# Transposes moved off the matrix engine to a DRAM block shuffle plus VectorE transpose, with pools, layer-norm, softmax and step order reworked

A Trainium2 kernel in Tile, reviewed for correctness before it was run.

## The reference

~~~python
import numpy as np
import jax
import jax.numpy as jnp
def _softmax(x, axis=-1):
    return jax.nn.softmax(x, axis=axis)
def _gelu(x):
    return jax.nn.gelu(x, approximate=True)
def _silu(x):
    return jax.nn.silu(x)
def _sigmoid(x):
    return jax.nn.sigmoid(x)
def _layernorm(x, axis=-1, eps=1e-5):
    m = jnp.mean(x, axis=axis, keepdims=True)
    v = jnp.var(x, axis=axis, keepdims=True)
    return (x - m) / jnp.sqrt(v + eps)
def _scatter_add(tgt, idx, src, axis=0):
    return tgt.at[idx].add(src)
def _segment_sum(src, seg, n):
    return jax.ops.segment_sum(src, seg, n)
kernel_name = 'mk_adj_preln_d2_adj_512_15693a'
def setup_inputs(seed: int = 0):
    np.random.seed(seed)
    _w = jnp.asarray
    def _rec_inputs():
        import jax
        import jax.numpy as jnp
        _gk = jax.random.key(seed)
        x = 7.22e-05 + 1 * jax.random.normal(jax.random.fold_in(_gk, 1), (128, 128, 512), jnp.float32)
        _w = (1.0 + jnp.arange(128, dtype=jnp.float32)) ** -0.5
        _w = _w / _w.mean()
        _pij = jnp.clip(0.125 * _w[:, None] * _w[None, :], 0.0, 1.0)
        _a = jax.random.uniform(jax.random.fold_in(_gk, 2), (128, 128)) < _pij
        _af = _a.astype(jnp.float32)
        adj = _af
        return x, adj
    x, adj = _rec_inputs()
    def _L0_gnn_setup():
        import jax, jax.numpy as jnp
        import numpy as np
        B, N, D = (8, 2048, 512)
        key = jax.random.key(seed)
        k1, k2, k3, k4, k5 = jax.random.split(key, 5)
        neuron_states = jax.random.normal(k1, (B, N, D), dtype=jnp.float32)
        adjacency = jax.random.randint(k2, (N, N), 0, 2).astype(jnp.float32)
        scale = 1.0 / np.sqrt(D)
        Wq = jax.random.normal(k3, (D, D), dtype=jnp.float32) * scale
        Wk = jax.random.normal(k4, (D, D), dtype=jnp.float32) * scale
        Wv = jax.random.normal(k5, (D, D), dtype=jnp.float32) * scale
        return {'neuron_states': neuron_states, 'adjacency': adjacency, 'Wq': Wq, 'Wk': Wk, 'Wv': Wv}
    _L0_gnn_all = _L0_gnn_setup()
    _L0_gnn_in = {k: v for k, v in _L0_gnn_all.items() if k in ('Wq', 'Wk', 'Wv', )}
    del _L0_gnn_all
    def _L1_gnn_setup():
        import jax, jax.numpy as jnp
        import numpy as np
        B, N, D = (4, 2048, 512)
        H, HD = (8, 64)
        key = jax.random.key(seed)
        ks = jax.random.split(key, 6)
        x = jax.random.normal(ks[0], (B, N, D), dtype=jnp.float32)
        adj = (jax.random.uniform(ks[1], (N, N)) < 0.1).astype(jnp.float32)
        adj = jnp.maximum(adj, jnp.eye(N, dtype=jnp.float32))
        s = 0.02
        Wq = jax.random.normal(ks[2], (D, H * HD), dtype=jnp.float32) * s
        Wk = jax.random.normal(ks[3], (D, H * HD), dtype=jnp.float32) * s
        Wv = jax.random.normal(ks[4], (D, H * HD), dtype=jnp.float32) * s
        bq = jnp.zeros((H * HD,), dtype=jnp.float32)
        bk = jnp.zeros((H * HD,), dtype=jnp.float32)
        bv = jnp.zeros((H * HD,), dtype=jnp.float32)
        return {'x': x, 'adj': adj, 'Wq': Wq, 'bq': bq, 'Wk': Wk, 'bk': bk, 'Wv': Wv, 'bv': bv}
    _L1_gnn_all = _L1_gnn_setup()
    _L1_gnn_in = {k: v for k, v in _L1_gnn_all.items() if k in ('Wq', 'bq', 'Wk', 'bk', 'Wv', 'bv', )}
    del _L1_gnn_all
    return {
        "x": x,
        "adj": adj,
        "L0_gnn_Wq": _L0_gnn_in["Wq"],
        "L0_gnn_Wk": _L0_gnn_in["Wk"],
        "L0_gnn_Wv": _L0_gnn_in["Wv"],
        "L1_gnn_Wq": _L1_gnn_in["Wq"],
        "L1_gnn_bq": _L1_gnn_in["bq"],
        "L1_gnn_Wk": _L1_gnn_in["Wk"],
        "L1_gnn_bk": _L1_gnn_in["bk"],
        "L1_gnn_Wv": _L1_gnn_in["Wv"],
        "L1_gnn_bv": _L1_gnn_in["bv"],
    }
def reference(x, adj, L0_gnn_Wq, L0_gnn_Wk, L0_gnn_Wv, L1_gnn_Wq, L1_gnn_bq, L1_gnn_Wk, L1_gnn_bk, L1_gnn_Wv, L1_gnn_bv):
    import jax
    import jax.numpy as jnp
    def _L0_gnn_ref(neuron_states, adjacency, Wq, Wk, Wv):
        import jax, jax.numpy as jnp
        import numpy as np
        B, N, D = (8, 2048, 512)
        q = jnp.einsum('bnd,ed->bne', neuron_states, Wq)
        k = jnp.einsum('bnd,ed->bne', neuron_states, Wk)
        v = jnp.einsum('bnd,ed->bne', neuron_states, Wv)
        rel = jnp.einsum('bnd,bmd->bnm', q, k)
        rel = adjacency.T[None, :, :] * rel
        rel = rel / jnp.linalg.norm(rel, axis=2, keepdims=True)
        return jnp.einsum('bnm,bmd->bnd', rel, v)
    def _L1_gnn_ref(x, adj, Wq, bq, Wk, bk, Wv, bv):
        import jax, jax.numpy as jnp
        import numpy as np
        B, N, D = (4, 2048, 512)
        H, HD = (8, 64)
        b, n, _ = x.shape
        q = (x @ Wq + bq).reshape(b, n, H, HD)
        k = (x @ Wk + bk).reshape(b, n, H, HD)
        v = (x @ Wv + bv).reshape(b, n, H, HD)
        scores = jnp.einsum('bihd,bjhd->bhij', q, k) / jnp.sqrt(jnp.float32(HD))
        mask = jnp.where(adj == 0, jnp.float32(-1000000000.0), jnp.float32(0.0))
        scores = scores + mask[None, None, :, :]
        weights = jax.nn.softmax(scores, axis=-1)
        out = jnp.einsum('bhij,bjhd->bihd', weights, v)
        return out.reshape(b, n, H * HD)
    h = jnp.maximum(_layernorm(x, axis=-1), 0.0)
    x = x + _L0_gnn_ref(h, adj, L0_gnn_Wq, L0_gnn_Wk, L0_gnn_Wv)
    h = jnp.maximum(_layernorm(x, axis=-1), 0.0)
    x = x + _L1_gnn_ref(h, adj, L1_gnn_Wq, L1_gnn_bq, L1_gnn_Wk, L1_gnn_bk, L1_gnn_Wv, L1_gnn_bv)
    return x
_drawn_inputs = setup_inputs
def setup_inputs(seed=0):
    import zlib
    import numpy as np
    out = dict(_drawn_inputs(seed))
    spreads = {'L1_gnn_bq': (0.0, 0.8), 'L1_gnn_bk': (0.0, 0.8), 'L1_gnn_bv': (0.0, 0.1)}
    factors = {'L1_gnn_Wq': 8.0, 'L1_gnn_Wk': 8.0}
    for name, (base, spread) in spreads.items():
        noise = np.random.default_rng([zlib.crc32(name.encode()), seed]).standard_normal(out[name].shape)
        drawn = base * np.exp(spread * noise) if base else spread * noise
        out[name] = jnp.asarray(drawn.astype(out[name].dtype))
    for name, factor in factors.items():
        out[name] = (out[name] * factor).astype(out[name].dtype)
    return out
~~~

## The kernel before

This version passed the check below.

~~~python
from contextlib import ExitStack
import concourse.bass as bass
import concourse.tile as tile
from concourse import mybir
from concourse.bass import ts
from concourse.masks import make_identity
from concourse._compat import with_exitstack
F32 = mybir.dt.float32
AF = mybir.ActivationFunctionType
ALU = mybir.AluOpType
AX = mybir.AxisListType
P = 128
G = 4
EPS = 1e-5
NEG = -1.0e9
@with_exitstack
def kernel_body(
    ctx: ExitStack,
    tc: tile.TileContext,
    x: bass.AP,
    adj: bass.AP,
    wq0: bass.AP,
    wk0: bass.AP,
    wv0: bass.AP,
    wq1: bass.AP,
    bq1: bass.AP,
    wk1: bass.AP,
    bk1: bass.AP,
    wv1: bass.AP,
    bv1: bass.AP,
    out: bass.AP,
):
    nc = tc.nc
    B, N, D = x.shape
    assert N == P and B % G == 0
    KD = D // P
    H, HD = 8, 64
    NH = KD
    NG = B // G
    HF = D // 2
    PSUM = bass.MemoryType.PSUM
    const = ctx.enter_context(tc.tile_pool(name="const", bufs=1))
    xpool = ctx.enter_context(tc.tile_pool(name="xpool", bufs=10))
    hpool = ctx.enter_context(tc.tile_pool(name="hpool", bufs=1))
    ppool = ctx.enter_context(tc.tile_pool(name="ppool", bufs=1))
    rpool = ctx.enter_context(tc.tile_pool(name="rpool", bufs=4))
    zpool = ctx.enter_context(tc.tile_pool(name="zpool", bufs=3))
    wpool = ctx.enter_context(tc.tile_pool(name="wpool", bufs=3))
    work = ctx.enter_context(tc.tile_pool(name="work", bufs=2))
    small = ctx.enter_context(tc.tile_pool(name="small", bufs=8))
    ps_mm = ctx.enter_context(tc.tile_pool(name="ps_mm", bufs=3, space=PSUM))
    ps_t = ctx.enter_context(tc.tile_pool(name="ps_t", bufs=2, space=PSUM))
    ps_s = ctx.enter_context(tc.tile_pool(name="ps_s", bufs=1, space=PSUM))
    ps_o = ctx.enter_context(tc.tile_pool(name="ps_o", bufs=1, space=PSUM))
    x_tiles = {}
    def load(g: int):
        for b in range(G):
            xb = xpool.tile([P, D], F32, tag="xb", name=f"xb_{g}_{b}")
            nc.sync.dma_start(xb, x[g * G + b])
            x_tiles[g, b] = xb
    load(0)
    ident = const.tile([P, P], F32, tag="ident", name="ident")
    make_identity(nc, ident)
    ones = const.tile([P, 1], F32, tag="ones", name="ones")
    nc.vector.memset(ones, 1.0)
    mhalf = const.tile([P, G], F32, tag="mhalf", name="mhalf")
    nc.vector.memset(mhalf, -0.5)
    W11, W21, W22, T1, T2, T3, T4N = range(7)
    wc = {
        n: const.tile([P, 7, 2, HF], F32, tag=f"wc_{n}", name=f"wc_{n}") for n in ("a", "v0", "q", "k", "v1")
    }
    def sums(n: str, w12, eng):
        c = wc[n]
        eng.tensor_tensor(c[:, T1], w12, c[:, W11], ALU.subtract)
        eng.tensor_tensor(c[:, T2], c[:, W22], c[:, T1], ALU.subtract)
        eng.tensor_tensor(c[:, T3], c[:, W22], w12, ALU.subtract)
        eng.tensor_tensor(c[:, T4N], c[:, W21], c[:, T2], ALU.subtract)
    raw = {}
    for name, w, tag in (("q", wq0, "pq"), ("k", wk0, "pk"), ("v", wv0, "pv0")):
        t = ppool.tile([P, KD, D], F32, tag=tag, name=f"raw_{name}")
        nc.scalar.dma_start(t, w.rearrange("(k p) d -> p k d", p=P))
        raw[name] = t
    adj_sb = const.tile([P, P], F32, tag="adj", name="adj_sb")
    nc.scalar.dma_start(adj_sb, adj)
    w12 = {}
    for name, w in (("q", wq1), ("k", wk1), ("v1", wv1)):
        wr = w.rearrange("(k p) d -> p k d", p=P)
        nc.scalar.dma_start(wc[name][:, W11 : W21 + 1].rearrange("p h k d -> p (h k) d"), wr[:, :, 0:HF])
        nc.scalar.dma_start(wc[name][:, W22], wr[:, 2:4, HF:D])
        w12[name] = rpool.tile([P, 2, HF], F32, tag="r", name=f"w12_{name}")
        nc.scalar.dma_start(w12[name], wr[:, 0:2, HF:D])
    bq_sb = const.tile([P, NH], F32, tag="bq", name="bq_sb")
    nc.gpsimd.dma_start(bq_sb, bq1.rearrange("(e p) -> p e", p=P))
    bk_sb = const.tile([P, NH], F32, tag="bk", name="bk_sb")
    nc.gpsimd.dma_start(bk_sb, bk1.rearrange("(e p) -> p e", p=P))
    bv_sb = const.tile([P, H * HD], F32, tag="bv", name="bv_sb")
    nc.gpsimd.dma_start(bv_sb, bv1.partition_broadcast(P))
    mask = const.tile([P, P], F32, tag="mask", name="mask")
    nc.vector.tensor_scalar(mask, adj_sb, 0.0, NEG, ALU.is_equal, ALU.mult)
    def place(n: str, m: int, ps, w12, copy):
        copy(wc[n][:, W11 if m < 2 else W21, m % 2, :], ps[:, 0:HF])
        copy(w12[:, m, :] if m < 2 else wc[n][:, W22, m % 2, :], ps[:, HF:D])
    a12 = zpool.tile([P, 2, HF], F32, tag="z", name="a12")
    for m in range(KD):
        pa = ps_mm.tile([P, D], F32, tag="mm", name=f"pa_{m}")
        for k in range(KD):
            nc.tensor.matmul(
                pa, lhsT=raw["q"][:, k, ts(m, P)], rhs=raw["k"][:, k, :],
                start=(k == 0), stop=(k == KD - 1),
            )
        place("a", m, pa, a12, nc.vector.tensor_copy)
    sums("a", a12, nc.vector)
    v12 = zpool.tile([P, 2, HF], F32, tag="z", name="v12")
    for m in range(KD):
        pt = ps_t.tile([P, KD, P], F32, tag="tp", name=f"pwv_{m}")
        for k in range(KD):
            nc.tensor.transpose(pt[:, k, :], raw["v"][:, k, ts(m, P)], ident)
        place("v0", m, pt.rearrange("p k e -> p (k e)"), v12, nc.scalar.copy)
    sums("v0", v12, nc.gpsimd)
    SC = HD**-0.5
    nc.gpsimd.tensor_scalar(wc["q"][:, 0:3], wc["q"][:, 0:3], SC, None, ALU.mult)
    nc.gpsimd.tensor_scalar(w12["q"], w12["q"], SC, None, ALU.mult)
    nc.gpsimd.tensor_scalar(bq_sb, bq_sb, SC, None, ALU.mult)
    for n in ("q", "k", "v1"):
        sums(n, w12[n], nc.gpsimd)
    EN = mybir.EngineType
    class Product:
        def __init__(self, layer, n: str, dest, turned: bool, bias=None, name: str = ""):
            self.h, self.c, self.dest, self.turned = layer, wc[n], dest, turned
            self.bias, self.name, self.ps, self.r = bias, name, {}, {}
        def quarter(self, i, j):
            if self.turned:
                return self.dest[:, 2 * j : 2 * j + 2, i * HF : (i + 1) * HF]
            return self.dest[:, 2 * i : 2 * i + 2, j * HF : (j + 1) * HF]
        def mm(self, bank: str, w: int, xs, first: bool):
            if first:
                self.ps[bank] = ps_mm.tile([P, 2, HF], F32, tag="mm", name=f"{self.name}_{bank}")
            ps = self.ps[bank]
            for m in range(2):
                for k in range(2):
                    ws, xk = self.c[:, w, k, :], xs[:, k, :]
                    lhsT, rhs = (ws[:, ts(m, P)], xk) if self.turned else (xk[:, ts(m, P)], ws)
                    nc.tensor.matmul(
                        ps[:, m, :], lhsT=lhsT, rhs=rhs,
                        start=first and m == 0 and k == 0, stop=k == 1, skip_group_check=True,
                    )
            return ps
        def copy(self, to, ps, j):
            if self.bias is None:
                nc.scalar.copy(to, ps)
            elif self.turned:
                for m in range(2):
                    nc.scalar.activation(
                        to[:, m, :], ps[:, m, :], AF.Identity,
                        bias=self.bias[:, 2 * j + m : 2 * j + m + 1],
                    )
            else:
                row = self.bias[:, j * HF : (j + 1) * HF]
                nc.vector.tensor_tensor(to, ps, row[:, None, :].to_broadcast([P, 2, HF]), ALU.add)
        def keep(self, key: str, ps, j):
            self.r[key] = rpool.tile([P, 2, HF], F32, tag="r", name=f"{self.name}_{key}")
            self.copy(self.r[key], ps, j)
        def add(self, i, j, ps, key: str):
            nc.vector.tensor_tensor(self.quarter(i, j), ps, self.r.pop(key), ALU.add)
        def P1(self):
            self.keep("r1", self.mm("x", W11, self.h.x11, True), 0)
        def P2(self):
            self.add(0, 0, self.mm("y", W21, self.h.x12, True), "r1")
        def P5(self):
            self.keep("r5", self.mm("z", T1, self.h.s[0], True), 1)
        def P6(self):
            self.keep("r2", self.mm("x", T2, self.h.s[1], False), 1)
        def P3(self):
            self.add(0, 1, self.mm("z", W22, self.h.s[3], False), "r2")
        def P7(self):
            self.add(1, 1, self.mm("x", T3, self.h.s[2], False), "r5")
        def P4(self):
            self.copy(self.quarter(1, 0), self.mm("x", T4N, self.h.x22, False), 0)
    class Layer:
        n: int
        def __init__(self, g: int):
            n, self.g = self.n, g
            self.stats, self.z = {}, {}
        def norm(self, b):
            n, g = self.n, self.g
            st = small.tile([P, 6], F32, tag=f"st{n}", name=f"st{n}_{g}_{b}")
            nc.vector.bn_stats(st, x_tiles[g, b])
            mv = small.tile([P, 2], F32, tag=f"mv{n}", name=f"mv{n}_{g}_{b}")
            nc.vector.bn_aggr(mv, st)
            rstd = small.tile([P, 1], F32, tag=f"rstd{n}", name=f"rstd{n}_{g}_{b}")
            nc.gpsimd.tensor_scalar(rstd, mv[:, 1:2], EPS, None, ALU.add)
            nc.gpsimd.tensor_tensor(rstd, rstd, mhalf[:, 0:1], ALU.pow)
            self.stats[b] = mv, rstd
        def normed(self, b):
            mv, rstd = self.stats.pop(b)
            z = zpool.tile([P, D], F32, tag="z", name=f"z{self.n}_{self.g}_{b}")
            nc.vector.tensor_scalar(
                z, x_tiles[self.g, b], mv[:, 0:1], rstd[:, 0:1], ALU.subtract, ALU.mult
            )
            self.z[b] = z
        def turn(self, b):
            n, g = self.n, self.g
            if b % 2 == 0:
                half = hpool.tile([P, KD, HF], F32, tag=f"h{n}{b // 2}", name=f"h{n}_{g}_{b // 2}")
                if b == 0:
                    self.half = [half]
                    self.x11, self.x12 = half[:, 0:2, :], half[:, 2:4, :]
                else:
                    self.half.append(half)
                    self.x21, self.x22 = half[:, 0:2, :], half[:, 2:4, :]
            z = self.z.pop(b)
            pt = ps_t.tile([P, KD, P], F32, tag="tp", name=f"pt{n}_{g}_{b}")
            for k in range(KD):
                nc.tensor.transpose(pt[:, k, :], z[:, ts(k, P)], ident)
            nc.scalar.activation(self.half[b // 2][:, :, ts(b % 2, P)], pt, AF.Relu)
            if b == G - 1:
                self.s = [
                    hpool.tile([P, 2, HF], F32, tag=f"s{n}{i}", name=f"s{n}_{g}_{i}") for i in range(4)
                ]
                for i, u, v, op in (
                    (0, self.x21, self.x22, ALU.add),
                    (1, self.s[0], self.x11, ALU.subtract),
                    (3, self.x12, self.s[1], ALU.subtract),
                    (2, self.x11, self.x21, ALU.subtract),
                ):
                    nc.vector.tensor_tensor(self.s[i], u, v, op)
        def turned(self, k, b):
            return self.half[b // 2][:, k, ts(b % 2, P)]
    class Layer0(Layer):
        n = 0
        def start(self):
            g = self.g
            self.gT = ppool.tile([P, KD, G * P], F32, tag="pgv", name=f"gT_{g}")
            self.v = ppool.tile([P, G, D], F32, tag="pv0", name=f"v0_{g}")
            self.G = Product(self, "a", self.gT, True, name=f"pg_{g}")
            self.V = Product(self, "v0", self.v, False, name=f"pv0_{g}")
        def R(self):
            pr = ps_o.tile([P, G, P], F32, tag="po", name=f"pr_{self.g}")
            for b in range(G):
                for k in range(KD):
                    nc.tensor.matmul(
                        pr[:, b, :], lhsT=self.turned(k, b), rhs=self.gT[:, k, ts(b, P)],
                        start=(k == 0), stop=(k == KD - 1),
                    )
            self.rel = work.tile([P, G, P], F32, tag="rel", bufs=1, name=f"rel_{self.g}")
            nc.vector.tensor_tensor(
                self.rel, pr, adj_sb[:, None, :].to_broadcast([P, G, P]), ALU.mult
            )
            self.sq = work.tile([P, G, P], F32, tag="sq", bufs=1, name=f"sq_{self.g}")
            nc.scalar.activation(self.sq, self.rel, AF.Square)
        def N(self):
            pn = ps_o.tile([P, G], F32, tag="po", name=f"pn_{self.g}")
            for b in range(G):
                nc.tensor.matmul(
                    pn[:, b : b + 1], lhsT=self.sq[:, b, :], rhs=ones, start=True, stop=True
                )
            self.rn = small.tile([P, G], F32, tag="rn", name=f"rn_{self.g}")
            nc.vector.tensor_copy(self.rn, pn)
            nc.gpsimd.tensor_tensor(self.rn, self.rn, mhalf, ALU.pow)
        def O(self, b):
            po = ps_t.tile([P, D], F32, tag="tp", name=f"po0_{self.g}_{b}")
            nc.tensor.matmul(po, lhsT=self.rel[:, b, :], rhs=self.v[:, b, :], start=True, stop=True)
            xb = x_tiles[self.g, b]
            nc.vector.scalar_tensor_tensor(xb, po, self.rn[:, b : b + 1], xb, ALU.mult, ALU.add)
    class Layer1(Layer):
        n = 1
        def start(self):
            g = self.g
            self.qT = ppool.tile([P, NH, G * P], F32, tag="pq", name=f"qT_{g}")
            self.kT = ppool.tile([P, NH, G * P], F32, tag="pk", name=f"kT_{g}")
            self.Q = Product(self, "q", self.qT, True, bq_sb, name=f"pq_{g}")
            self.K = Product(self, "k", self.kT, True, bk_sb, name=f"pk_{g}")
            self.s1, self.rs, self.wT = {}, {}, {}
        def start_v(self):
            self.v = ppool.tile([P, G, D], F32, tag="pgv", name=f"v1_{self.g}")
            self.V = Product(self, "v1", self.v, False, bv_sb, name=f"pv1_{self.g}")
        def S(self, b):
            g = self.g
            pss = ps_s.tile([P, 2, NH, P], F32, tag="ps", name=f"pss_{g}_{b}")
            for k in range(NH):
                for r in range(2):
                    rows = slice(r * HD, (r + 1) * HD)
                    nc.tensor.matmul(
                        pss[:, r, k, :],
                        lhsT=self.qT[rows, k, ts(b, P)], rhs=self.kT[rows, k, ts(b, P)],
                        start=True, stop=True,
                    )
            s = work.tile([P, H, P], F32, tag="s", name=f"s_{g}_{b}")
            nc.vector.tensor_tensor(
                s, pss.rearrange("p r k j -> p (r k) j"),
                mask[:, None, :].to_broadcast([P, H, P]), ALU.add,
            )
            nmax = small.tile([P, H], F32, tag="nmax", name=f"nmax_{g}_{b}")
            nc.vector.tensor_reduce(nmax, s, AX.X, ALU.max, negate=True)
            total = small.tile([P, H], F32, tag="total", name=f"total_{g}_{b}")
            for i in range(H):
                nc.scalar.activation(
                    s[:, i, :], s[:, i, :], AF.Exp, bias=nmax[:, i : i + 1],
                    accum_out=total[:, i : i + 1],
                )
            self.rs[b] = small.tile([P, H], F32, tag="rs", name=f"rs_{g}_{b}")
            nc.vector.reciprocal(self.rs[b], total)
            self.s1[b] = s
        def W(self, b):
            g, s = self.g, self.s1.pop(b)
            wT = wpool.tile([P, H, P], F32, tag="wT", name=f"wT_{g}_{b}")
            for r in range(2):
                pt = ps_t.tile([P, NH, P], F32, tag="tp", name=f"pw_{g}_{b}_{r}")
                for k in range(NH):
                    nc.tensor.transpose(pt[:, k, :], s[:, r * NH + k, :], ident)
                if r == 0:
                    nc.scalar.copy(wT[:, :NH, :], pt)
                else:
                    nc.vector.tensor_copy(wT[:, NH:, :], pt)
            self.wT[b] = wT
        def A(self, b):
            g, wT, xb = self.g, self.wT.pop(b), x_tiles.pop((self.g, b))
            po = ps_o.tile([P, NH, 2, HD], F32, tag="po", name=f"po1_{g}_{b}")
            for k in range(NH):
                for r in range(2):
                    nc.tensor.matmul(
                        po[:, k, r, :],
                        lhsT=wT[:, r * NH + k, :], rhs=self.v[:, b, ts(2 * k + r, HD)],
                        start=True, stop=True,
                    )
            o = work.tile([P, NH, 2, HD], F32, tag="o", name=f"o_{g}_{b}")
            nc.vector.tensor_tensor(
                o, po,
                self.rs.pop(b).rearrange("p (r k) -> p k r", r=2)[:, :, :, None].to_broadcast(
                    [P, NH, 2, HD]
                ),
                ALU.mult,
            )
            nc.gpsimd.tensor_tensor(xb, xb, o.rearrange("p k r d -> p (k r d)"), ALU.add)
            nc.sync.dma_start(out[g * G + b], xb)
    ORDER = """
        m.normed0 m.normed1 l.Q.P1 p.A2 l.Q.P2 p.A3 l.Q.P5 l.Q.P6 l.Q.P3 m.turn0 m.turn1
        m.normed2 m.normed3 l.Q.P7 l.K.P1 l.Q.P4 l.K.P2 l.K.P5 m.turn2 m.turn3 l.K.P6 l.K.P3
        l.K.P7 m.start m.G.P1 l.K.P4 m.G.P2 l.S0 m.G.P5 m.G.P6 l.S1 m.G.P3 m.G.P7 m.V.P1 m.G.P4
        l.W0 m.V.P2 l.S2 m.V.P5 m.R m.V.P6 l.W1 m.V.P3 l.S3 m.N m.V.P7 l.start_v l.V.P1 m.V.P4
        m.O0 m.O1 n.norm0 n.norm1 l.V.P2 m.O2 m.O3 n.norm2 n.norm3 l.V.P5 n.normed0 l.W2 l.V.P6
        n.normed1 l.V.P3 l.W3 l.V.P7 n.normed2 l.A0 n.turn0 n.turn1 n.normed3 l.A1 l.V.P4 n.turn2 n.turn3
        n.start f.norm0 f.norm1 f.norm2 f.norm3
    """.split()
    LAST = """
        l.Q.P1 p.A2 l.Q.P2 p.A3 l.Q.P5 l.Q.P6 l.Q.P3 l.Q.P7 l.K.P1 l.Q.P4 l.K.P2 l.K.P5 l.K.P6
        l.K.P3 l.K.P7 l.start_v l.V.P1 l.K.P4 l.V.P2 l.S0 l.V.P5 l.S1 l.V.P6 l.V.P3 l.W0 l.S2
        l.V.P7 l.A0 l.W1 l.S3 l.V.P4 l.A1 l.W2 l.A2 l.W3 l.A3
    """.split()
    def run(order, **who):
        for step in order:
            name, *path = step.split(".")
            at = who.get(name)
            if at is None:
                continue
            if len(path) == 2:
                getattr(getattr(at, path[0]), path[1])()
            elif path[0][-1].isdigit():
                getattr(at, path[0][:-1])(int(path[0][-1]))
            else:
                getattr(at, path[0])()
    with tc.manual_schedule(engines={EN.PE}):
        p, l, m = None, None, Layer0(0)
        for b in range(G):
            m.norm(b)
        for g in range(NG):
            if g + 1 < NG:
                load(g + 1)
            n = Layer1(g)
            f = Layer0(g + 1) if g + 1 < NG else None
            run(ORDER, p=p, l=l, m=m, n=n, f=f)
            p, l, m = l, n, f
        run(LAST, p=p, l=l)
_INS = [
    "x", "adj", "L0_gnn_Wq", "L0_gnn_Wk", "L0_gnn_Wv",
    "L1_gnn_Wq", "L1_gnn_bq", "L1_gnn_Wk", "L1_gnn_bk", "L1_gnn_Wv", "L1_gnn_bv",
]
def kernel(**inputs):
    import numpy as _np
    import concourse.bacc as _bacc
    import concourse.tile as _tile
    from concourse import mybir as _mybir
    from concourse.bass_utils import run_bass_kernel_spmd as _run
    nc = _bacc.Bacc("TRN2", target_bir_lowering=False, num_devices=1)
    arrays, args = {}, []
    for name in _INS:
        a = _np.ascontiguousarray(inputs[name])
        arrays[f"in_{name}_dram"] = a
        args.append(
            nc.dram_tensor(f"in_{name}_dram", a.shape, _mybir.dt.from_np(a.dtype), kind="ExternalInput").ap()
        )
    shape = inputs["x"].shape
    out = nc.dram_tensor("out_0_dram", shape, _mybir.dt.float32, kind="ExternalOutput").ap()
    with _tile.TileContext(nc) as tc:
        kernel_body(tc, *args, out)
    r = _run(nc, [arrays], core_ids=[0])
    return r.results[0]["out_0_dram"]
~~~

## The change

The version takes the activation and attention-weight transposes off TensorE. ScalarE writes the normalised activations, or the softmax exponentials, in 32-column blocks. A DRAM scratch tile redistributes those blocks over partitions, and one VectorE 32x32 transpose finishes the layout. The freed PSUM banks go to the product and output pools, normalisation is folded into a Relu activation with scale and shift, and the step order is rewritten so that the longer transpose path hides behind the matmuls.

~~~diff
--- before.py
+++ after.py
@@ -43,16 +43,19 @@
     xpool = ctx.enter_context(tc.tile_pool(name="xpool", bufs=10))
     hpool = ctx.enter_context(tc.tile_pool(name="hpool", bufs=1))
     ppool = ctx.enter_context(tc.tile_pool(name="ppool", bufs=1))
     rpool = ctx.enter_context(tc.tile_pool(name="rpool", bufs=4))
-    zpool = ctx.enter_context(tc.tile_pool(name="zpool", bufs=3))
+    npool = ctx.enter_context(tc.tile_pool(name="npool", bufs=3))
+    tpool = ctx.enter_context(tc.tile_pool(name="tpool", bufs=2))
     wpool = ctx.enter_context(tc.tile_pool(name="wpool", bufs=3))
     work = ctx.enter_context(tc.tile_pool(name="work", bufs=2))
     small = ctx.enter_context(tc.tile_pool(name="small", bufs=8))
-    ps_mm = ctx.enter_context(tc.tile_pool(name="ps_mm", bufs=3, space=PSUM))
-    ps_t = ctx.enter_context(tc.tile_pool(name="ps_t", bufs=2, space=PSUM))
+    scratch = ctx.enter_context(
+        tc.tile_pool(name="scratch", bufs=4, space=bass.MemoryType.DRAM)
+    )
+    ps_mm = ctx.enter_context(tc.tile_pool(name="ps_mm", bufs=4, space=PSUM))
     ps_s = ctx.enter_context(tc.tile_pool(name="ps_s", bufs=1, space=PSUM))
-    ps_o = ctx.enter_context(tc.tile_pool(name="ps_o", bufs=1, space=PSUM))
+    ps_o = ctx.enter_context(tc.tile_pool(name="ps_o", bufs=2, space=PSUM))
     x_tiles = {}
     def load(g: int):
         for b in range(G):
             xb = xpool.tile([P, D], F32, tag="xb", name=f"xb_{g}_{b}")
@@ -99,9 +102,9 @@
     nc.vector.tensor_scalar(mask, adj_sb, 0.0, NEG, ALU.is_equal, ALU.mult)
     def place(n: str, m: int, ps, w12, copy):
         copy(wc[n][:, W11 if m < 2 else W21, m % 2, :], ps[:, 0:HF])
         copy(w12[:, m, :] if m < 2 else wc[n][:, W22, m % 2, :], ps[:, HF:D])
-    a12 = zpool.tile([P, 2, HF], F32, tag="z", name="a12")
+    a12 = npool.tile([P, 2, HF], F32, tag="e", name="a12")
     for m in range(KD):
         pa = ps_mm.tile([P, D], F32, tag="mm", name=f"pa_{m}")
         for k in range(KD):
             nc.tensor.matmul(
@@ -109,11 +112,11 @@
                 start=(k == 0), stop=(k == KD - 1),
             )
         place("a", m, pa, a12, nc.vector.tensor_copy)
     sums("a", a12, nc.vector)
-    v12 = zpool.tile([P, 2, HF], F32, tag="z", name="v12")
+    v12 = npool.tile([P, 2, HF], F32, tag="e", name="v12")
     for m in range(KD):
-        pt = ps_t.tile([P, KD, P], F32, tag="tp", name=f"pwv_{m}")
+        pt = ps_mm.tile([P, KD, P], F32, tag="mm", name=f"pwv_{m}")
         for k in range(KD):
             nc.tensor.transpose(pt[:, k, :], raw["v"][:, k, ts(m, P)], ident)
         place("v0", m, pt.rearrange("p k e -> p (k e)"), v12, nc.scalar.copy)
     sums("v0", v12, nc.gpsimd)
@@ -123,8 +126,18 @@
     nc.gpsimd.tensor_scalar(bq_sb, bq_sb, SC, None, ALU.mult)
     for n in ("q", "k", "v1"):
         sums(n, w12[n], nc.gpsimd)
     EN = mybir.EngineType
+    TB, BK = 4, 32
+    def move_blocks(src, n: int, name: str):
+        f = 8 * BK // n
+        d = scratch.tile([n, P, TB, f], F32, tag=f"d{n}", name=f"d_{name}")
+        nc.sync.dma_start(d.rearrange("n p j f -> p n (j f)"), src.rearrange("p n j f -> p n (j f)"))
+        u = tpool.tile([P, n * TB, f], F32, tag="u", name=f"u_{name}")
+        dv = d.rearrange("n (i q) j f -> j q (n i) f", q=BK)
+        for j in range(TB):
+            nc.sync.dma_start(u[j * BK : (j + 1) * BK], dv[j])
+        return u
     class Product:
         def __init__(self, layer, n: str, dest, turned: bool, bias=None, name: str = ""):
             self.h, self.c, self.dest, self.turned = layer, wc[n], dest, turned
             self.bias, self.name, self.ps, self.r = bias, name, {}, {}
@@ -179,52 +192,57 @@
     class Layer:
         n: int
         def __init__(self, g: int):
             n, self.g = self.n, g
-            self.stats, self.z = {}, {}
+            self.mv = small.tile([P, G, 2], F32, tag=f"mv{n}", bufs=2, name=f"mv{n}_{g}")
+            self.rstd = small.tile([P, G], F32, tag=f"rstd{n}", bufs=2, name=f"rstd{n}_{g}")
+            self.shift = small.tile([P, G], F32, tag=f"shift{n}", bufs=2, name=f"shift{n}_{g}")
+            self.half = {}
         def norm(self, b):
             n, g = self.n, self.g
             st = small.tile([P, 6], F32, tag=f"st{n}", name=f"st{n}_{g}_{b}")
             nc.vector.bn_stats(st, x_tiles[g, b])
-            mv = small.tile([P, 2], F32, tag=f"mv{n}", name=f"mv{n}_{g}_{b}")
-            nc.vector.bn_aggr(mv, st)
-            rstd = small.tile([P, 1], F32, tag=f"rstd{n}", name=f"rstd{n}_{g}_{b}")
-            nc.gpsimd.tensor_scalar(rstd, mv[:, 1:2], EPS, None, ALU.add)
-            nc.gpsimd.tensor_tensor(rstd, rstd, mhalf[:, 0:1], ALU.pow)
-            self.stats[b] = mv, rstd
-        def normed(self, b):
-            mv, rstd = self.stats.pop(b)
-            z = zpool.tile([P, D], F32, tag="z", name=f"z{self.n}_{self.g}_{b}")
-            nc.vector.tensor_scalar(
-                z, x_tiles[self.g, b], mv[:, 0:1], rstd[:, 0:1], ALU.subtract, ALU.mult
+            nc.vector.bn_aggr(self.mv[:, b, :], st)
+            if b % 2:
+                two = slice(b - 1, b + 1)
+                mean, rstd, shift = self.mv[:, two, 0], self.rstd[:, two], self.shift[:, two]
+                nc.gpsimd.tensor_scalar(rstd, self.mv[:, two, 1], EPS, None, ALU.add)
+                nc.gpsimd.tensor_tensor(rstd, rstd, mhalf[:, 0:2], ALU.pow)
+                nc.vector.scalar_tensor_tensor(shift, mean, -1.0, rstd, ALU.mult, ALU.mult)
+        def turn(self, i):
+            n, g = self.n, self.g
+            hn = npool.tile([P, 2, TB, KD, BK], F32, tag="e", name=f"hn{n}_{g}_{i}")
+            for r in range(2):
+                b = 2 * i + r
+                nc.scalar.activation(
+                    hn[:, r], x_tiles[g, b].rearrange("p (k j q) -> p j k q", j=TB, q=BK), AF.Relu,
+                    bias=self.shift[:, b : b + 1], scale=self.rstd[:, b : b + 1],
+                )
+            u = move_blocks(hn.rearrange("p n j k q -> p n j (k q)"), 2, f"h{n}_{g}_{i}")
+            half = hpool.tile([P, KD, HF], F32, tag=f"h{n}{i}", name=f"h{n}_{g}_{i}")
+            nc.vector.transpose(
+                half.rearrange("p k (t i) -> p t k i", i=BK), u.rearrange("p t (k q) -> p t k q", q=BK)
             )
-            self.z[b] = z
-        def turn(self, b):
+            self.half[i] = half
+            if i == 0:
+                self.x11, self.x12 = half[:, 0:2, :], half[:, 2:4, :]
+            else:
+                self.x21, self.x22 = half[:, 0:2, :], half[:, 2:4, :]
+        def sums(self):
             n, g = self.n, self.g
-            if b % 2 == 0:
-                half = hpool.tile([P, KD, HF], F32, tag=f"h{n}{b // 2}", name=f"h{n}_{g}_{b // 2}")
-                if b == 0:
-                    self.half = [half]
-                    self.x11, self.x12 = half[:, 0:2, :], half[:, 2:4, :]
-                else:
-                    self.half.append(half)
-                    self.x21, self.x22 = half[:, 0:2, :], half[:, 2:4, :]
-            z = self.z.pop(b)
-            pt = ps_t.tile([P, KD, P], F32, tag="tp", name=f"pt{n}_{g}_{b}")
-            for k in range(KD):
-                nc.tensor.transpose(pt[:, k, :], z[:, ts(k, P)], ident)
-            nc.scalar.activation(self.half[b // 2][:, :, ts(b % 2, P)], pt, AF.Relu)
-            if b == G - 1:
-                self.s = [
-                    hpool.tile([P, 2, HF], F32, tag=f"s{n}{i}", name=f"s{n}_{g}_{i}") for i in range(4)
-                ]
-                for i, u, v, op in (
-                    (0, self.x21, self.x22, ALU.add),
-                    (1, self.s[0], self.x11, ALU.subtract),
-                    (3, self.x12, self.s[1], ALU.subtract),
-                    (2, self.x11, self.x21, ALU.subtract),
-                ):
-                    nc.vector.tensor_tensor(self.s[i], u, v, op)
+            self.s = {
+                i: hpool.tile([P, 2, HF], F32, tag=f"s{n}{i}", name=f"s{n}_{g}_{i}")
+                for i in ((0, 1, 2, 3) if n == 0 else (0, 1, 3))
+            }
+            if n:
+                self.s[2] = self.x21
+            for i, u, v, op in (
+                (0, self.x21, self.x22, ALU.add),
+                (1, self.s[0], self.x11, ALU.subtract),
+                (3, self.x12, self.s[1], ALU.subtract),
+                (2, self.x11, self.x21, ALU.subtract),
+            ):
+                nc.vector.tensor_tensor(self.s[i], u, v, op)
         def turned(self, k, b):
             return self.half[b // 2][:, k, ts(b % 2, P)]
     class Layer0(Layer):
         n = 0
@@ -257,9 +275,9 @@
             self.rn = small.tile([P, G], F32, tag="rn", name=f"rn_{self.g}")
             nc.vector.tensor_copy(self.rn, pn)
             nc.gpsimd.tensor_tensor(self.rn, self.rn, mhalf, ALU.pow)
         def O(self, b):
-            po = ps_t.tile([P, D], F32, tag="tp", name=f"po0_{self.g}_{b}")
+            po = ps_o.tile([P, D], F32, tag="po", name=f"po0_{self.g}_{b}")
             nc.tensor.matmul(po, lhsT=self.rel[:, b, :], rhs=self.v[:, b, :], start=True, stop=True)
             xb = x_tiles[self.g, b]
             nc.vector.scalar_tensor_tensor(xb, po, self.rn[:, b : b + 1], xb, ALU.mult, ALU.add)
     class Layer1(Layer):
@@ -269,9 +287,9 @@
             self.qT = ppool.tile([P, NH, G * P], F32, tag="pq", name=f"qT_{g}")
             self.kT = ppool.tile([P, NH, G * P], F32, tag="pk", name=f"kT_{g}")
             self.Q = Product(self, "q", self.qT, True, bq_sb, name=f"pq_{g}")
             self.K = Product(self, "k", self.kT, True, bk_sb, name=f"pk_{g}")
-            self.s1, self.rs, self.wT = {}, {}, {}
+            self.rs, self.wT = {}, {}
         def start_v(self):
             self.v = ppool.tile([P, G, D], F32, tag="pgv", name=f"v1_{self.g}")
             self.V = Product(self, "v1", self.v, False, bv_sb, name=f"pv1_{self.g}")
         def S(self, b):
@@ -284,36 +302,28 @@
                         pss[:, r, k, :],
                         lhsT=self.qT[rows, k, ts(b, P)], rhs=self.kT[rows, k, ts(b, P)],
                         start=True, stop=True,
                     )
-            s = work.tile([P, H, P], F32, tag="s", name=f"s_{g}_{b}")
-            nc.vector.tensor_tensor(
-                s, pss.rearrange("p r k j -> p (r k) j"),
-                mask[:, None, :].to_broadcast([P, H, P]), ALU.add,
-            )
-            nmax = small.tile([P, H], F32, tag="nmax", name=f"nmax_{g}_{b}")
-            nc.vector.tensor_reduce(nmax, s, AX.X, ALU.max, negate=True)
-            total = small.tile([P, H], F32, tag="total", name=f"total_{g}_{b}")
+            sc = pss.rearrange("p r k j -> p (r k) j")
+            nc.vector.tensor_tensor(sc, sc, mask[:, None, :].to_broadcast([P, H, P]), ALU.add)
+            nmax = small.tile([P, H], F32, tag="nmax", bufs=2, name=f"nmax_{g}_{b}")
+            nc.vector.tensor_reduce(nmax, sc, AX.X, ALU.max, negate=True)
+            total = small.tile([P, H], F32, tag="total", bufs=2, name=f"total_{g}_{b}")
+            e = npool.tile([P, TB, H, BK], F32, tag="e", name=f"e_{g}_{b}")
             for i in range(H):
                 nc.scalar.activation(
-                    s[:, i, :], s[:, i, :], AF.Exp, bias=nmax[:, i : i + 1],
-                    accum_out=total[:, i : i + 1],
+                    e[:, :, i, :], sc[:, i, :].rearrange("p (j q) -> p j q", q=BK), AF.Exp,
+                    bias=nmax[:, i : i + 1], accum_out=total[:, i : i + 1],
                 )
-            self.rs[b] = small.tile([P, H], F32, tag="rs", name=f"rs_{g}_{b}")
+            self.rs[b] = small.tile([P, H], F32, tag="rs", bufs=4, name=f"rs_{g}_{b}")
             nc.vector.reciprocal(self.rs[b], total)
-            self.s1[b] = s
-        def W(self, b):
-            g, s = self.g, self.s1.pop(b)
-            wT = wpool.tile([P, H, P], F32, tag="wT", name=f"wT_{g}_{b}")
-            for r in range(2):
-                pt = ps_t.tile([P, NH, P], F32, tag="tp", name=f"pw_{g}_{b}_{r}")
-                for k in range(NH):
-                    nc.tensor.transpose(pt[:, k, :], s[:, r * NH + k, :], ident)
-                if r == 0:
-                    nc.scalar.copy(wT[:, :NH, :], pt)
-                else:
-                    nc.vector.tensor_copy(wT[:, NH:, :], pt)
-            self.wT[b] = wT
+            u = move_blocks(e.rearrange("p j h q -> p (j h q)").rearrange(
+                "p (n j f) -> p n j f", n=1, j=TB), 1, f"w_{g}_{b}")
+            self.wT[b] = wpool.tile([P, H, P], F32, tag="wT", name=f"wT_{g}_{b}")
+            nc.vector.transpose(
+                self.wT[b].rearrange("p h (t i) -> p t h i", i=BK),
+                u.rearrange("p t (h q) -> p t h q", q=BK),
+            )
         def A(self, b):
             g, wT, xb = self.g, self.wT.pop(b), x_tiles.pop((self.g, b))
             po = ps_o.tile([P, NH, 2, HD], F32, tag="po", name=f"po1_{g}_{b}")
             for k in range(NH):
@@ -333,20 +343,19 @@
             )
             nc.gpsimd.tensor_tensor(xb, xb, o.rearrange("p k r d -> p (k r d)"), ALU.add)
             nc.sync.dma_start(out[g * G + b], xb)
     ORDER = """
-        m.normed0 m.normed1 l.Q.P1 p.A2 l.Q.P2 p.A3 l.Q.P5 l.Q.P6 l.Q.P3 m.turn0 m.turn1
-        m.normed2 m.normed3 l.Q.P7 l.K.P1 l.Q.P4 l.K.P2 l.K.P5 m.turn2 m.turn3 l.K.P6 l.K.P3
-        l.K.P7 m.start m.G.P1 l.K.P4 m.G.P2 l.S0 m.G.P5 m.G.P6 l.S1 m.G.P3 m.G.P7 m.V.P1 m.G.P4
-        l.W0 m.V.P2 l.S2 m.V.P5 m.R m.V.P6 l.W1 m.V.P3 l.S3 m.N m.V.P7 l.start_v l.V.P1 m.V.P4
-        m.O0 m.O1 n.norm0 n.norm1 l.V.P2 m.O2 m.O3 n.norm2 n.norm3 l.V.P5 n.normed0 l.W2 l.V.P6
-        n.normed1 l.V.P3 l.W3 l.V.P7 n.normed2 l.A0 n.turn0 n.turn1 n.normed3 l.A1 l.V.P4 n.turn2 n.turn3
-        n.start f.norm0 f.norm1 f.norm2 f.norm3
+        m.sums l.Q.P1 p.A2 l.Q.P2 p.A3 l.Q.P5 l.Q.P6 l.Q.P3 l.Q.P7 l.K.P1 l.Q.P4 l.K.P2 l.K.P5 l.K.P6
+        l.K.P3 l.K.P7 m.start m.G.P1 l.K.P4 m.G.P2 l.S0 m.G.P5 m.G.P6 m.G.P3 l.S1 m.G.P7 m.V.P1
+        m.G.P4 m.V.P2 m.R m.V.P5 m.V.P6 l.S2 m.V.P3 m.N m.V.P7 l.start_v l.V.P1 m.V.P4
+        m.O0 m.O1 n.norm0 n.norm1 n.turn0 l.V.P2 m.O2 m.O3 n.norm2 n.norm3 n.turn1 l.S3 l.V.P5 l.V.P6
+        l.A0 l.V.P3 l.V.P7 l.A1 l.V.P4 n.sums n.start
+        f.norm0 f.norm1 f.norm2 f.norm3 f.turn0 f.turn1
     """.split()
     LAST = """
         l.Q.P1 p.A2 l.Q.P2 p.A3 l.Q.P5 l.Q.P6 l.Q.P3 l.Q.P7 l.K.P1 l.Q.P4 l.K.P2 l.K.P5 l.K.P6
-        l.K.P3 l.K.P7 l.start_v l.V.P1 l.K.P4 l.V.P2 l.S0 l.V.P5 l.S1 l.V.P6 l.V.P3 l.W0 l.S2
-        l.V.P7 l.A0 l.W1 l.S3 l.V.P4 l.A1 l.W2 l.A2 l.W3 l.A3
+        l.K.P3 l.K.P7 l.start_v l.V.P1 l.K.P4 l.S0 l.V.P2 l.V.P5 l.S1 l.V.P6 l.V.P3 l.V.P7
+        l.S2 l.V.P4 l.A0 l.S3 l.A1 l.A2 l.A3
     """.split()
     def run(order, **who):
         for step in order:
             name, *path = step.split(".")
@@ -362,8 +371,10 @@
     with tc.manual_schedule(engines={EN.PE}):
         p, l, m = None, None, Layer0(0)
         for b in range(G):
             m.norm(b)
+        m.turn(0)
+        m.turn(1)
         for g in range(NG):
             if g + 1 < NG:
                 load(g + 1)
             n = Layer1(g)
~~~

## The check

The check is the build for the chip, then a run in the instruction-level simulator with its race detector on. The run must end, and the outputs must be finite and agree with the reference within bounds. The ways it can end:

A. it passes
B. a data race: two accesses to the same memory (SBUF, PSUM or DRAM) that nothing orders, a PSUM bank conflict among them
C. a semaphore race: a wait that different increments can meet, or an increment or clear that is not ordered with a wait and can change what the wait sees
D. deadlock or hang: instructions wait on each other for ever, whether the build finds the cycle, the simulator stops, or the run times out
E. NaN or inf turns up in an output or on the way
F. wrong values: finite, but they differ from the reference by more than the check allows
G. a read of memory that was never written or still holds another tile's data, or an access out of bounds
H. the build refuses the kernel: no space, an operand or instruction that the hardware rules do not allow, or a check of the builder such as low-precision accumulation
I. the chip stops the program with an error

## The review, before the run

**Order of steps (riskiest).** PE runs in code order, and dependencies follow the order in which the code issues accesses. Every consumer must therefore come after all of its producers in `ORDER`.

- `S0` reads `qT` and `kT` for tokens of half 0. Those are quarters (0,0) and (0,1), from P2 and P3, both earlier. `S2` needs P7 and P4, also earlier.
- `m.R` needs all of `gT`, and `m.G.P4` precedes it. `m.O0` follows `m.V.P4`.
- `l.A0` does not hold. The new order reads `l.S3 l.V.P5 l.V.P6 l.A0 l.V.P3 l.V.P7 l.A1 l.V.P4`.
  - `A(0)` uses `rhs=self.v[:, b, ts(2 * k + r, HD)]` for k 0..3 and r 0..1, so it reads columns 0..511 of `v[:, 0]`.
  - `V` is not turned, so `quarter(0, 1)` is `dest[:, 0:2, 256:512]`. Its only writer is P3, through `self.add(0, 1, ...)`.
  - At `A0` only P2's quarter, columns 0..255, has been written. The matmuls with k = 2 and 3 read columns 256..511 too early.
  - The old order had `l.V.P3 l.W3 l.V.P7 n.normed2 l.A0`, which was correct. `LAST` is correct too.

The first occurrence is trip g = 1, where `l` is `Layer1(0)`. Tile `v1_0` has tag `pgv` with one slot, and `gT_1` filled that slot earlier in the same trip. Bytes 1024..2047 of each partition therefore still hold `gT_1`. No wait can repair this, because P3 is recorded as a write that follows A0's read. It is an ordered stale read rather than a race.

**Block shuffle.** `u[j*32+q', n*4+i, k*32+q]` receives `hn[i*32+q', n, j, k, q]`. After the 32x32 transpose, `half[j*32+a, k, n*128+i*32+b]` is token i*32+b of batch n, feature k*128+j*32+a. That is the layout the products expect. The same working gives `wT[key, h, query]`. Merging `(n i)` is legal, since four steps of i equal one of n. DRAM tiles are pool tiles, so write-then-read is tracked. The four-dimensional fp32 operands of `nc.vector.transpose` are a smaller doubt.

**Slots and deadlock.**
- `n.turn1` writes `h11` only after `l.V.P4` releases the old half, so its `u` is held until then.
- S3's `u` takes the other `tpool` slot. It drains into `wT_3` once A0 frees `wT_0`.
- A0, A1 and V.P4 need neither `n.turn1`'s transpose nor `wT_3`, so there is no cycle.
- `e` slots free as soon as the scratch write is done. `mm` never needs more than four slots, and `r` fits its four.
- The ten `xb` slots recycle through p.A2, p.A3, l.A0 and l.A1 before `f.norm`.

**Space.** SBUF comes to roughly 209,900 bytes per partition. The Trainium skill's SBUF page leaves about 208 KiB (212,992) usable, so it fits with about 3 KB spare. PSUM is 4 + 2 + 2 = 8 banks.

**In-place sum.** For layer 1, `self.s[2] = self.x21` is overwritten last, after `s[0]` has read it. No product reads x21, and `turned` is used only in layer 0. Safe.

**PSUM in place.** `tensor_tensor(sc, sc, mask...)` has one PSUM input and an fp32 output, as the Trainium skill's PSUM page requires. The next matmuls start fresh. Safe.

**Numerics.** `shift = -mean * rstd`, then Relu of `x * rstd + shift`, matches the layer norm. The pairwise `rstd` covers columns b-1 and b. The exponentials still subtract the row maximum and accumulate `total` per head.

**Least trust:** `l.A0` ahead of `l.V.P3`. The simulator refuses these matmuls' reads of bytes that belong to an earlier tile. If it did not, the last four heads of the first batch in most groups would be wrong but finite.

Chances: A 3%, B 3%, C 1%, D 6%, E 1%, F 8%, G 70%, H 7%, I 1%.

Forecast: G

## The result

The version read memory that it had not written, or went out of bounds.

~~~text
RuntimeError: Attempt to read data for sbuf tensor v1_0_833 (id: 143) accessed memory that's potentially conflicting with
  - gT_1_620 (line 251, id: 114)
~~~

## The repair

A later version passed the same check. Against the failing version:

~~~diff
--- before.py
+++ after.py
@@ -348,7 +348,7 @@
         l.K.P3 l.K.P7 m.start m.G.P1 l.K.P4 m.G.P2 l.S0 m.G.P5 m.G.P6 m.G.P3 l.S1 m.G.P7 m.V.P1
         m.G.P4 m.V.P2 m.R m.V.P5 m.V.P6 l.S2 m.V.P3 m.N m.V.P7 l.start_v l.V.P1 m.V.P4
         m.O0 m.O1 n.norm0 n.norm1 n.turn0 l.V.P2 m.O2 m.O3 n.norm2 n.norm3 n.turn1 l.S3 l.V.P5 l.V.P6
-        l.A0 l.V.P3 l.V.P7 l.A1 l.V.P4 n.sums n.start
+        l.V.P3 l.A0 l.V.P7 l.A1 l.V.P4 n.sums n.start
         f.norm0 f.norm1 f.norm2 f.norm3 f.turn0 f.turn1
     """.split()
     LAST = """
~~~

## Why

**Fault.** The rewritten `ORDER` places a step that reads `v` before the step that writes half of what is read:

`l.A0 l.V.P3 l.V.P7 l.A1 l.V.P4 n.sums n.start`

**What `A0` reads.** The matmuls in `A` use `rhs=self.v[:, b, ts(2 * k + r, HD)]`, with k from 0 to 3, r from 0 to 1 and HD = 64. For b = 0 they cover columns 0 to 511 of `v[:, 0]`.

**Who writes those columns.** `V` is built with `turned` False, so `quarter` returns `self.dest[:, 2 * i : 2 * i + 2, j * HF : (j + 1) * HF]`, with HF = 256.
- `P2` writes quarter (0, 0): batches 0 and 1, columns 0 to 255. It stands before `A0`.
- `P3` writes quarter (0, 1): batches 0 and 1, columns 256 to 511, by `self.add(0, 1, self.mm("z", W22, self.h.s[3], False), "r2")`. It stands after `A0`.
- `P7` and `P4` write batches 2 and 3, which `A0` does not touch.

The products for k = 0 and 1 are therefore sound. The first bad read is k = 2, r = 0, at columns 256 to 319.

**How the message comes about.** In trip g = 0, `l` is None and no `l` step runs. At its end `l` becomes `Layer1(0)` and `m` becomes `Layer0(1)`.

In trip g = 1, `m.start` makes `gT_1` with tag `pgv`, and the `m.G` steps fill all of it. `l.start_v` then makes `v1_0` with the same tag. `ppool` has `bufs=1`, so `v1_0` takes the slot that `gT_1` had.

By `A0`, `P2` has written only its quarter. In each partition, bytes 1024 to 2047 of the slot are still those of `gT_1`. The simulator names this pair: `v1_0_833` is read and the bytes belong to `gT_1_620`.

No wait can mend this. A dependency joins a read to writes that came before it in the code. `P3` comes later, so it is recorded as a write that must follow the read. The order is enforced, and it is the wrong one. `A0` would meet the same state in every later trip. `LAST` places `l.V.P3` before `l.A0`, so the last group is not affected.

**Repair.** The one changed line becomes

`l.V.P3 l.A0 l.V.P7 l.A1 l.V.P4 n.sums n.start`

Both quarters of batches 0 and 1 are now written before `A0` and `A1`, and the reads depend on those writes. `P3` can move there because `P5` and `P6`, which open its bank and keep `r2`, already stand earlier. `A2` and `A3` run in the next trip or in `LAST`, after `P7` and `P4`. This cures the fault: the data read is now the data that was computed.

The repair leaves everything else alone: the DRAM block shuffle, the VectorE transposes, the pool sizes, the in-place mask addition, the paired `rstd` and the aliased `self.s[2]`. None of them has a part in the fault, and the repaired version passes with all of them in place.

**Not settled.** The message does not print the reading instruction. The code leaves only `A0`, since no other step reads `v1_0` before `P3`. How far the output would have been off without the refusal is not run.

## On a chip

By the code, it would do harm: the matmuls would multiply leftover `gT_1` values as if they were `v`, giving wrong numbers for heads 4 to 7 of the first batch of every group but the last, and nothing in the kernel would raise an error. The later `P3` write is ordered after the read, so the stale read would recur rather than depend on timing. No chip run is shown.

## The review in hindsight

The forecast was right. The deciding step was to turn each `V` step into the quarter it writes and set that against the columns `A(0)` reads: "At `A0` only P2's quarter, columns 0..255, has been written." Counting trips and following the tag `pgv` then gave the pair of tiles in the tool's message, `v1_0` over `gT_1`, in trip g = 1. The remark that `P3` "is recorded as a write that follows A0's read" separated this rightly from a data race.

One weak point of the write-up, though not of the sum, which a recount of the tiles in the code bears out, is that "roughly 209,900 bytes per partition" is stated without its terms. With only about 3 KB claimed spare, a reader cannot check that closure from the text. The outcome does not contradict it.

## What to carry to other kernels

When a hand-written step order is changed, list for each step the slices it reads and the slices it writes, and check that every slice read has its writer earlier in the new order. A tile filled in quarters is not ready when its first quarter is. Automatic dependencies honour the order of the code, so a consumer issued too early gets an ordered stale read rather than a wait. If the tile shares a one-slot tag, the unwritten part may still hold the earlier tile's data.
